# A change to a kernel

A Trainium2 kernel in raw Bass. Each change is traced through the code before it is run; then its result is given, and at the end why.

## The inputs

From the reference program:

~~~python
kernel_name = 'mk_xattn_ffn_d2_seqx_r4_f62a4c'
~~~

The reference program's inputs, by name, type and shape:

~~~text
x: float32 [8, 256, 256]
ctx_1024: float32 [8, 256, 256]
mask_BxSxS2_bf0: bool [8, 256, 256]
L0_xattn_Wq: float32 [256, 256]
L0_xattn_bq: float32 [256]
L0_xattn_Wk: float32 [256, 256]
L0_xattn_bk: float32 [256]
L0_xattn_Wv: float32 [256, 256]
L0_xattn_bv: float32 [256]
L0_xattn_Wo: float32 [256, 256]
L0_xattn_bo: float32 [256]
L0_xattn_rel_k_table: float32 [33, 16]
L0_xattn_rel_v_table: float32 [33, 16]
L0_ffn_W_router: float32 [256, 4]
L0_ffn_W1: float32 [4, 256, 1024]
L0_ffn_b1: float32 [4, 1024]
L0_ffn_Wo: float32 [1024, 256]
L0_ffn_bo: float32 [256]
L0_ffn_ln_gamma: float32 [256]
L0_ffn_ln_beta: float32 [256]
L1_xattn_Wq: float32 [256, 256]
L1_xattn_Wk: float32 [256, 256]
L1_xattn_Wv: float32 [256, 256]
L1_xattn_Wout: float32 [256, 256]
L1_xattn_b_out: float32 [256]
L1_ffn_weight: float32 [256, 256]
~~~

## The kernel

This version passes the check below. Parts that the changes do not touch are left out, as marked.

~~~python
from contextlib import ExitStack
import numpy as np
import concourse.bass as bass
from concourse import mybir
F32 = mybir.dt.float32
BF16 = mybir.dt.bfloat16
U8 = mybir.dt.uint8
ALU = mybir.AluOpType
ACT = mybir.ActivationFunctionType
AX = mybir.AxisListType
P = 128
B, S, D = 8, 256, 256
H = 16
DK = D // H
T = S // P
C = D // P
E, I = 4, 1024
IC = I // P
R = 16
NREL = 2 * R + 1
XLO = -(P + R)
XN = 2 * (P + R)
# ... lines 23 to 27 left out
QPART = [0, 0, 1, 0, 2, 1]
KPART = [0, 1, 0, 2, 0, 1]
STACK = len(QPART) * DK
# ... lines 31 to 37 stand in the diff
    "ctxT_psum": 1, "ctxT_sbuf": 1, "xT_psum": 1, "xT_sbuf": 1, "q_psum": 1, "k_psum": 1, "v_psum": 1, "v_sbuf": 4,
    "f32_ready": 3, "part1": 3, "resid": 3, "part2": 3, "part3": 3,
# ... lines 40 to 46 stand in the diff
    "logits": 1, "route": 4, "onehot": 1, "ohT_psum": 3, "ohT_sbuf": 1, "x_expert": E, "h_psum": IC // 2, "gelu": IC // 2,
    "ffn_psum": 1, "ffn_sum": 1, "ffn_scale": 2, "x2_ready": 1,
    "q_psum": 1, "k_psum": 1, "v_psum": 1, "v_sbuf": 2,
    "f32_ready": 2, "part1": 2, "resid": 2, "part2": 2, "part3": 2,
    "k_written": 16, "q_written": 16, "q_stacked": 96, "k_stacked": 96,
    "mask_loaded": 16, "mask_scaled": 1, "mask_ready": T,
    "scores": PAIRS, "masked": PAIRS, "negmax": PAIRS, "exped": 2 * PAIRS, "wT_psum": SLOTS, "wT_sbuf": SLOTS,
    "weighed": PAIRS, "inverted": T, "rinv": T, "oT": 1, "y_psum": 1, "x3_ready": 1,
    "amax": 3, "zq": 3, "aq": 1, "aT_psum": 1, "aT_sbuf": 1, "bit_psum": 1, "out_sbuf": 1, "stored": 16,
}
def attention_steps(thread):
    out = []
# ... lines 59 to 81 stand in the diff
    out = [("P", "load", 0)]
    groups, started, last = list(BESIDE), False, False
    for step in attention_steps("A"):
        out.append(("A",) + step)
        out += [("B",) + s for s in FFN_START.get(step, [])]
        started = started or step == ("S", 4)
        last = last or step == ("S", PAIRS - 1)
# ... lines 89 to 108 stand in the diff
        def sb(name, shape, dt=F32):
            return stack.enter_context(nc.sbuf_tensor(name, shape, dt))
        def dram(name, shape, dt=F32):
            return nc.dram_tensor(name, shape, dt, kind="Internal").ap()
# ... lines 113 to 117 left out
        wr = sb("wr", [P, C, E])
        w1 = sb("w1", [P, E, C, I])
# ... lines 120 to 122 left out
        rows = sb("rows", [P, 8, D])
        BV_D, BV_O0, BV_O1, BO0, BF_, GAMMA, BETA, BO1 = range(8)
        chb = sb("chb", [P, 6, C])
# ... lines 126 to 131 left out
        b1p = low_rows[0:3 * E, :].bitcast(BF16)[:, 0:I]
        EC0 = 2 * R
        EC = low_rows[EC0:EC0 + R, :].rearrange("p (t h s) -> p t h s", t=T, h=H)
# ... lines 135 to 141 left out
        V2 = sb("V2", [P, 2, T, H, 2 * DK])
        ET = sb("ET", [P, T, H, P])
        Y = sb("Y", [P, T, D])
# ... lines 145 to 150 stand in the diff
        MA = sb("MA", [P, T, S])
        V2B = sb("V2B", [P, T, H, 2 * DK])
        q1_mem = sb("q1_mem", [P, 2048])
# ... lines 154 to 160 left out
        W = sb("W", [P, W_RING, 2, S])
# ... lines 162 to 164 left out
        SM = wt_mem[:, 1024:2048].rearrange("p (a h s) -> p a h s", a=2, h=2)
        RT = sb("RT", [P, T, C, P])
        RV = sb("RV", [P, H, 2 * R])
        OT = sb("OT", [P, C, S])
# ... lines 169 to 188 left out
        room_a = [split_room(et_mem, 0), split_room(et_mem, 7 * C * S // 2), split_room(wt_mem[:, :], 2048)]
        room_b = [split_room(q1_mem[:, :], 0)] * 2
# ... lines 191 to 198 left out
        rv_scr = dram("rv_scr", (T, H, DK, P))
        relv_small = dram("relv_small", (3, NREL, DK))
        relv_pad = dram("relv_pad", (3, XN, DK))
        sems = {("A", n): new_sem("a_" + n) for n in PER_A}
        sems.update({("B", n): new_sem("b_" + n) for n in PER_B})
        PER = {k: (PER_A if k[0] == "A" else PER_B)[k[1]] for k in sems}
# ... lines 205 to 207 left out
        w_loaded, aux_loaded, const_made = new_sem("w_loaded"), new_sem("aux_loaded"), new_sem("const_made")
# ... lines 209 to 214 left out
        def sig(ins, thread, name, by=1):
            ins.then_inc(sems[sem_of(thread, name)], by)
            raised[sem_of(thread, name)] += by
        def waiter(eng, it, off, carrier=None):
            def wait(thread, *names, n=None):
                for name in names:
                    key = sem_of(thread, name)
                    per = PER[key]
                    value = (off + SHIFT[thread] + (1 if key[0] == "B" else 0)) * per + (per if n is None else n)
                    assert n is None or 0 < n <= per, (key, n)
                    if isinstance(it, int):
                        if 0 <= it + off + SHIFT[thread] < B:
                            eng.wait_ge(sems[key], it * per + value)
                    else:
                        assert value > 0, (key, value)
                        eng.wait_ge(sems[key], it * per + value)
                        if carrier is not None:
                            eng.nop().then_inc(carrier, 1)
# ... lines 233 to 243 left out
        rk = k1f[0:DK, 0:NREL]
        rkd = k1f[0:DK, 64:64 + 3 * NREL].rearrange("p (a b) -> p a b", a=3)
# ... lines 246 to 248 left out
        rv3 = Z[0:NREL, 0, 0:3 * DK].rearrange("p (a d) -> p a d", a=3)
        rvb = Z[0:NREL, 1, 0:2 * DK].rearrange("p (a d) -> p a d", a=2)
        rvrow = OT[:, 0, 0:2 * DK].rearrange("p (a d) -> p a d", a=2)
        b1v = [et_mem[0:E, i * I:(i + 1) * I] for i in range(2)]
        b1bf = [QS[0:E, 4 * i:4 * i + 4, :].rearrange("p h s -> p (h s)") for i in range(3)]
        wb = CTB[:, :, :]
        wbq = XTB[:, :, :]
        wbbf = AQ
# ... lines 257 to 263 stand in the diff
            eng.wait_ge(setup_dve, 1)
            eng.wait_ge(wtr_sbuf, 8)
        @block.sync
        def _(sp):
            for m, w in enumerate([Wq0, Wk0, Wv0, Wo0, Wq1, Wk1, Wv1, Wo1]):
                sp.dma_start(WST[:, m, :, :], w.rearrange("(o p) d -> p o d", p=P)).then_inc(w_loaded, 16)
            sp.dma_start(wb, Wb.rearrange("(o p) d -> p o d", p=P)).then_inc(w_loaded, 16)
            sp.wait_ge(rel_step, 1)
            for a in range(3):
                sp.dma_start(relv_small[a], rv3[:, a, :]).then_inc(rel_dma, 16)
            sp.wait_ge(rel_dma, 48)
            low, mid = -R - XLO + 1, NREL - 2
            for a in range(3):
                sp.dma_start(relv_pad[a, 0:low, :], relv_small[a, 0:1, :].broadcast_to([low, DK])).then_inc(rel_dma, 16)
                sp.dma_start(relv_pad[a, low:low + mid, :], relv_small[a, 1:1 + mid, :]).then_inc(rel_dma, 16)
                sp.dma_start(relv_pad[a, low + mid:XN, :], relv_small[a, NREL - 1:NREL, :].broadcast_to([XN - low - mid, DK])).then_inc(rel_dma, 16)
            sp.wait_ge(rel_dma, 48 + 144)
            def toeplitz(a, first, n):
                return bass.AP(relv_pad.tensor, (a * XN + first) * DK, [[DK, P], [1, n * DK]])
            sp.dma_start(relv_d[:, :, :].rearrange("p s d -> p (s d)"), toeplitz(0, -(P - 1) - XLO, P + 1)).then_inc(relv_tab, 16)
            sp.dma_start(relv_o[:, 0, :, :].rearrange("p s d -> p (s d)"), toeplitz(1, 1 - XLO, R + 1)).then_inc(relv_tab, 16)
            sp.dma_start(relv_o[:, 1, :, :].rearrange("p s d -> p (s d)"), toeplitz(2, -(P + R - 1) - XLO, R + 1)).then_inc(relv_tab, 16)
            sp.wait_ge(relk_done, 1)
            for j, part in enumerate(KPART):
                sp.dma_start(relk_st[j * DK:(j + 1) * DK, :, :], rkP[part]).then_inc(relv_tab, 16)
            for i in range(3):
                sp.dma_start(b1p[i * E:(i + 1) * E, :], b1bf[i]).then_inc(relv_tab, 16)
            sp.wait_ge(relv_tab, 16 * 12)
            def body(it, off, steps, with_a):
                wait = waiter(sp, it, off, sync_passed)
# ... lines 294 to 298 left out
                def write(thread, kind, room, dst, o, done):
                    wait(thread, "part2", "part3", n=o + 1)
                    if o < 2 or thread == "B":
                        wait({"P": "A", "B": "b"}[thread], kind + "_stacked")
                    sig(sp.dma_start(dst.rearrange("i g p t -> p (i g) t"), room[2].rearrange("p i g t -> p (i g) t")), thread, done, 16)
                def stack_up(thread, kind, src, dst):
                    for j, part in enumerate(QPART if kind == "q" else KPART):
                        sig(sp.dma_start(dst[j * DK:(j + 1) * DK, :, :], src[part].rearrange("g (h d) t -> d (g h) t", d=DK)), thread, kind + "_stacked", 16)
                for thread, step, n in steps:
                    if (thread, step) == ("P", "load"):
                        wait("A", "xT_psum")
# ... lines 310 to 316 stand in the diff
                        for v in range(T):
                            wait("P", f"k{v}_written")
                            stack_up("P", "k", scr["A"]["k"][v], KS[:, v, :, :])
                    elif (thread, step) == ("P", "q_stack"):
                        wait("P", "q_written")
                        stack_up("P", "q", scr["A"]["q"], QS[:, :, :])
                    elif (thread, step) == ("A", "R") and n % 4 == 3:
                        qt = n // 4
                        wait("A", "relv_sbuf", n=qt + 1)
                        if qt == 0:
                            wait("a", "relv_loaded")
# ... lines 328 to 342 stand in the diff
                            wait("B", "k_written")
                            wait("B", "h_psum")
# ... lines 345 to 347 left out
                    elif (thread, step) == ("B", "bit"):
                        wait("B", "out_sbuf")
                        sig(sp.dma_start(tiles(batch_of(out, "B")), FB[:, :, :]), "B", "stored", 16)
            iterations(sp, body)
            sp.wait_ge(sems["B", "stored"], (1 + B) * 16)
        @block.gpsimd
        def _(pool):
            G = nc.gpsimd
            G.memset(ident[:, :], 0.0).then_inc(const_made, 1)
            G.memset(ones, 1.0).then_inc(const_made, 1)
            G.memset(halfs[:, :], -0.5).then_inc(const_made, 1)
            G.memset(V2[:, :, :, :, :], 0.0).then_inc(const_made, 1)
            G.memset(V2B[:, :, :, :], 0.0).then_inc(const_made, 1)
            pool.wait_ge(const_made, 5)
            G.memset(EC, 0.0).then_inc(const_made, 1)
            pool.wait_ge(const_made, 6)
            G.affine_select(out=ident[:, :], in_=ident[:, :], compare_op=ALU.not_equal, fill=1.0, base=0,
                            pattern=[[-1, P]], channel_multiplier=1).then_inc(const_made, 1)
            pool.wait_ge(const_made, 7)
            G.tensor_copy(ident_bf[:, :], ident[:, :]).then_inc(const_made, 1)
# ... lines 368 to 387 stand in the diff
            pool.wait_ge(const_made, CONSTS)
            for n, times in PER_B.items():
                pool.nop().then_inc(sems["B", n], times)
            pool.nop().then_inc(batches_setup, 1)
            setup_over(pool)
            def body(it, off, steps, with_a):
                wait = waiter(pool, it, off)
                def power(thread, n):
                    m = small[thread]
                    wait(thread, "stats", n=4 * (n + 1))
                    sig(G.tensor_tensor(m["rs"][:, :], m["ve"][:, :], halfs[:, :], ALU.pow), thread, "rstd")
                def carry():
                    G.tensor_tensor(hold[:, :], halfs[:, 0:1], halfs[:, 1:2], ALU.add)
                def add_row(dst, src, row):
                    return G.tensor_tensor(dst[:, :, :], src[:, :, :], rows[:, row:row + 1, :].broadcast_to([P, T, D]), ALU.add)
                for thread, step, n in steps:
                    if step == "stats":
# ... lines 405 to 410 stand in the diff
                        sig(add_row(XO, X, BO0), "P", "base")
                    elif (thread, step) == ("A", "copy"):
# ... lines 413 to 415 left out
                        sig(G.tensor_copy(CTB[:, :, :], CTT[:, :, :]), "A", "ctx_copied")
                    elif (thread, step) == ("B", "ffn_xT"):
                        wait("B", "xn_ready", n=1)
                        wait("b", "stored")
                        sig(add_row(FB, XNB, BF_), "B", "ffn_base")
                    elif (thread, step) == ("B", "ffn_end"):
                        wait("B", "x2_ready")
                        sig(add_row(FB, Z, BO1), "B", "base")
                    elif (thread, step) == ("B", "mask") and n == 1:
# ... lines 425 to 427 left out
                        sig(G.tensor_scalar(MA[:, :, :], MK[:, :, :], MASKED, None, ALU.mult), "B", "mask_scaled")
                        wait("B", "mask_scaled")
                        carry()
                        for t in range(T):
                            sig(G.affine_select(out=MA[:, t, :], in_=MA[:, t, :], compare_op=ALU.is_ge, fill=MASKED,
                                                base=t * P, pattern=[[-1, S]], channel_multiplier=1), "B", "mask_ready")
            iterations(pool, body)
# ... lines 435 to 440 stand in the diff
            setup_over(act)
# ... lines 442 to 453 stand in the diff
                    nk = S if thread == "A" or qt else P
                    wait(thread, "negmax", n=p + 1)
# ... lines 456 to 460 left out
                    elif p == 0:
                        wait(other, "wT_psum")
                        wait("b", "rinv")
                    for i in range(2):
                        h = 2 * p + i
                        src = bank(p % 2)[:, i * S:i * S + nk] if thread == "A" else SM[:, p % 2, i, 0:nk]
                        sig(A.activation(W[:, p % W_RING, i, 0:nk], src, ACT.Exp, bias=m["nm"][:, h:h + 1],
                                         scale=1.0 if thread == "A" else DK ** -0.5,
                                         accum_out=m["sums"][:, qt, h % H:h % H + 1]), thread, "exped")
                for thread, step, n in steps:
# ... lines 471 to 474 left out
                    elif (thread, step) == ("P", "xT"):
                        wait("P", "xT_psum")
                        wait("A", "q_psum")
                        sig(A.activation(XT[:, :, :], halves(6), ACT.Copy), "P", "xT_sbuf")
                    elif (thread, step) == ("P", "f32") and n == 0:
                        wait("P", "q_psum")
                        wait("A", "scores")
                        for g in range(C):
                            ins = A.activation(room_a[0][0][:, g, :], halves(6)[:, g, :], ACT.Identity, bias=chb[:, 0, g:g + 1])
                        sig(ins, "P", "f32_ready")
                    elif (thread, step) == ("P", "f32"):
                        v = n - 1
                        wait("P", "k_psum")
                        if v == 1:
                            wait("A", "relv_psum", "pv_psum")
                        for g in range(C):
                            for kt in range(T):
# ... lines 492 to 499 stand in the diff
                            wait("P", "q_written", "k0_written")
                        if n < 8:
                            sig(A.activation(ET[:, n // 4, :, (n % 4) * 32:(n % 4 + 1) * 32],
                                             bank(7 - n % 2).rearrange("p (q h) -> p h q", h=H), ACT.Copy), "P", "rel_sbuf")
                        else:
                            for t in range(T):
                                at = R if t == 0 else 0
                                sig(A.activation(EC[:, t, :, at:at + R],
                                                 bank(7)[EC0:EC0 + R, t * 256:(t + 1) * 256].rearrange("p (q h) -> p h q", h=H), ACT.Copy), "P", "rel_sbuf")
                    elif (thread, step) == ("A", "S"):
                        exponentials("A", n)
                    elif (thread, step) == ("A", "R") and n % 4 == 3:
                        qt = n // 4
                        wait("A", "relv_psum", n=qt + 1)
                        if qt == 0:
                            wait("a", "relv_written")
                        else:
                            wait("A", "relv_written", n=64)
                        sig(A.activation(RV[:, :, :], bank(RVB).rearrange("p (q h) -> p h q", h=H), ACT.Copy), "A", "relv_sbuf")
                    elif (thread, step) == ("B", "ffn_xT"):
                        wait("B", "xT_psum", n=1)
                        wait("b", "q_psum")
                        sig(A.activation(XTB[:, :, :], halves(6), ACT.Copy), "B", "xT_sbuf")
                    elif (thread, step) == ("B", "gelu"):
# ... lines 524 to 526 left out
                        sig(A.activation(GT[:, 2 * n:2 * n + 2, :], bank(6 + n % 2).rearrange("p (i s) -> p i s", i=2), ACT.Gelu), "B", "gelu")
                    elif (thread, step) == ("B", "l1_xT"):
                        wait("B", "xT_psum", n=2)
                        wait("B", "x_expert", "logits")
                        sig(A.activation(XTB[:, :, :], halves(7), ACT.Copy), "B", "xT_sbuf")
                    elif (thread, step) == ("B", "l1_f32"):
                        if n == 0:
                            wait("B", "k_psum", "ffn_psum")
# ... lines 535 to 542 stand in the diff
        @block.vector
        def _(dve):
            V = nc.vector
# ... lines 546 to 551 left out
            after(V.tensor_tensor(rv3[:, 1, :], rv3[:, 0, :], rvb[:, 1, :], ALU.subtract))
            V.tensor_tensor(rv3[:, 2, :], rv3[:, 0, :], rvb[:, 0, :], ALU.subtract).then_inc(rel_step, 1)
            bvh = rows[:, BV_D, :].rearrange("p (h d) -> p h d", h=H)
# ... lines 555 to 590 left out
            def body(it, off, steps, with_a):
                wait = waiter(dve, it, off)
                other = "A" if with_a else "b"
                def stats(thread, n, src, eps):
                    m = small[thread]
                    for t in range(T):
                        ins = V.bn_stats(m["st6"][:, t, :], src[:, t, :])
                    sig(ins, thread, "stats")
                    wait(thread, "stats", n=4 * n + 1)
# ... lines 600 to 602 left out
                    sig(ins, thread, "stats", 2)
                    wait(thread, "stats", n=4 * n + 3)
                    sig(V.tensor_scalar(m["ve"][:, :], m["mv"][:, :, 1], eps, None, ALU.add), thread, "stats")
                def normed(thread, n, src, dst):
                    m = small[thread]
                    wait(thread, "rstd", n=n + 1)
# ... lines 609 to 620 stand in the diff
                    sv = bank(p % 2).rearrange("p (h s) -> p h s", h=2)
                    if thread == "A":
                        sig(V.tensor_reduce(nm[:, 2 * p:2 * p + 2], sv, AX.X, ALU.max, negate=True), thread, "negmax")
                        return
                    qt = p // QPAIRS
# ... lines 626 to 628 left out
                    elif p == 0:
                        wait("B", "mask_ready")
                        if with_a:
                            wait("A", "relv_psum", "pv_psum")
# ... lines 633 to 640 left out
                    sig(V.tensor_scalar(nm[:, 2 * p:2 * p + 2], mx[:, 2 * p:2 * p + 2], -(DK ** -0.5), None, ALU.mult), "B", "negmax")
                def probs_T(thread, p):
# ... lines 643 to 645 left out
                    src = bank(PW0 + slot(p) % 2).rearrange("p (h k q) -> p k h q", h=2, k=T)[:, 0:nk, :, :]
                    if thread == "A":
                        if p == 0:
                            wait("a", "relv_psum", "pv_psum")
                            wait("b", "weighed", "exped")
                            wait("A", "k1_written")
                        elif p == QPAIRS:
                            wait("A", "relv_psum", "pv_psum", n=1)
                        sig(V.tensor_copy(WT_[:, 0:nk, 2 * hp:2 * hp + 2, :], src), "A", "wT_sbuf")
# ... lines 655 to 659 left out
                        sig(V.tensor_copy(WTB[:, p % 2, 0:nk, :, :], src), "B", "wT_sbuf")
                def inverse(thread, qt):
                    m = small[thread]
                    wait(thread, "exped", n=(qt + 1) * H)
                    if qt:
                        wait(thread, "wT_psum", n=INV_SLOT[0] + 1)
# ... lines 666 to 668 left out
                    else:
                        wait(other, "wT_psum")
# ... lines 671 to 677 left out
                    wait(thread, "wT_psum", n=INV_SLOT[qt] + 1)
                    sig(V.tensor_copy(RT[:, qt, :, :], bank(PW0 + INV_SLOT[qt] % 2)[:, 0:D].rearrange("p (g q) -> p g q", g=C)), thread, "wT_sbuf")
                po = bank(PO).rearrange("p (t g q) -> p g t q", t=T, g=C)
                ot = OT[:, :, :].rearrange("p g (t q) -> p g t q", t=T)
                rt = RT[:, :, :, :].rearrange("p t g q -> p g t q")
                for thread, step, n in steps:
# ... lines 684 to 686 left out
                    elif (thread, step) == ("P", "normed"):
                        wait("P", "ctxT_psum")
                        normed("P", 0, X, CT)
                    elif (thread, step) == ("P", "v"):
                        wait("P", "v_psum")
                        wait("A", "pv_psum")
                        vp = bank(5).rearrange("p (k h a d) -> p k h a d", k=T, a=2, d=DK)
                        for a in range(2):
                            for var in range(2):
                                dst = V2[:, var, :, :, :].rearrange("p k (h a) d -> p k h a d", a=2)[:, :, :, a, a * DK:(a + 1) * DK]
                                first, last = (BV_D, BV_D) if var == 0 else (BV_O0, BV_O1)
                                row = rows[:, first:last + 1, :].rearrange("p k (h a d) -> p k h a d", a=2, d=DK)[:, :, :, a, :]
# ... lines 699 to 717 stand in the diff
                        sig(V.tensor_tensor(Y[:, :, :], halves(RVB), XO[:, :, :], ALU.add), "A", "x1_ready")
                    elif (thread, step) == ("B", "stats"):
                        if n == 0:
                            wait("a", "x1_ready")
                        stats("B", n, (Y, None, Z, Z)[n], LN_EPS)
                    elif (thread, step) == ("B", "normed"):
                        if n == 0:
                            wait("b", "aq")
                        normed("B", n, (Y, None, Z, Z)[n], XNB)
# ... lines 727 to 730 left out
                        sig(V.tensor_reduce(lmax[:, :], lp, AX.X, ALU.max), "B", "route")
# ... lines 732 to 736 left out
                        sig(V.tensor_tensor(lg[:, :, :], lg[:, :, :], firsts[:, :, :], ALU.mult), "B", "route")
                        wait("B", "route", n=3)
                        sig(V.tensor_reduce(lmax[:, :], lg[:, :, :], AX.X, ALU.max), "B", "route")
# ... lines 740 to 748 left out
                            sig(V.tensor_copy(ohT[:, :], bank(6)[0:3 * E, 0:S // 2].bitcast(BF16)), "B", "ohT_sbuf")
# ... lines 750 to 753 left out
                            sig(V.tensor_tensor(XE[:, 2 * n + e, :, :], XTB[:, :, :], bank(7 - n).rearrange("p (e s) -> p e s", e=2)[:, e:e + 1, :].broadcast_to([P, C, S]), ALU.mult), "B", "x_expert")
                    elif (thread, step) == ("B", "ffn_sum"):
                        wait("B", "ffn_psum", "ffn_base")
                        sig(V.tensor_tensor(XNB[:, :, :], halves(6), FB[:, :, :], ALU.add), "B", "ffn_sum")
                        wait("B", "ffn_sum")
                        stats("B", 1, XNB, FFN_EPS)
                    elif (thread, step) == ("B", "ffn_end"):
                        normed("B", 1, XNB, XNB)
                        wait("B", "xn_ready", n=2)
                        sig(V.tensor_tensor(XNB[:, :, :], XNB[:, :, :], rows[:, GAMMA:GAMMA + 1, :].broadcast_to([P, T, D]), ALU.mult), "B", "ffn_scale")
                        wait("B", "ffn_scale", n=1)
                        sig(V.tensor_tensor(XNB[:, :, :], XNB[:, :, :], rows[:, BETA:BETA + 1, :].broadcast_to([P, T, D]), ALU.add), "B", "ffn_scale")
                        wait("B", "ffn_scale", n=2)
                        sig(V.tensor_tensor(Z[:, :, :], Y[:, :, :], XNB[:, :, :], ALU.add), "B", "x2_ready")
                        wait("B", "x2_ready")
                    elif (thread, step) == ("B", "l1_v"):
                        wait("B", "v_psum")
                        wait("b", "weighed")
                        vp = bank(6).rearrange("p (k h a d) -> p k h a d", k=T, a=2, d=DK)
# ... lines 773 to 780 stand in the diff
                        sig(V.tensor_tensor(ot, po, rt, ALU.mult), "B", "oT")
                    elif (thread, step) == ("B", "l1_output"):
                        wait("B", "y_psum", "base")
                        sig(V.tensor_tensor(Z[:, :, :], halves(5), FB[:, :, :], ALU.add), "B", "x3_ready")
                        wait("B", "x3_ready")
                    elif (thread, step) == ("B", "quantise"):
                        wait("B", "xn_ready")
                        sig(V.tensor_reduce(am[:, 0, :], XNB[:, :, :], AX.X, ALU.max, apply_absolute_value=True), "B", "amax")
                        wait("B", "amax", n=1)
                        sig(V.tensor_scalar(am[:, 0, :], am[:, 0, :], BIT_EPS, None, ALU.add), "B", "amax")
                        wait("B", "amax", n=2)
                        V.reciprocal(am[:, 1, :], am[:, 0, :])
                        sig(V.tensor_scalar(am[:, 2, :], am[:, 0, :], wscale[:, :], 1.0 / 127.0, ALU.mult, ALU.mult), "B", "amax")
# ... lines 794 to 798 left out
                        sig(V.tensor_scalar(XNB[:, :, :], XNB[:, :, :], 127.0, -128.0, ALU.min, ALU.max), "B", "zq")
                        wait("B", "zq", n=2)
                        sig(V.tensor_scalar(XNB[:, :, :], XNB[:, :, :], ROUND, None, ALU.add), "B", "zq")
                        wait("B", "zq", n=3)
                        sig(V.tensor_scalar(AQ, XNB[:, :, :], -ROUND, None, ALU.add), "B", "aq")
                    elif (thread, step) == ("B", "bit_T"):
                        wait("B", "aT_psum")
                        sig(V.tensor_copy(AQT, bank(5)[:, 0:D].bitcast(BF16).rearrange("p (c s) -> p c s", c=C)), "B", "aT_sbuf")
# ... lines 807 to 813 left out
        def _(pe):
# ... lines 815 to 833 left out
            def body(it, off, steps, with_a):
                wait = waiter(pe, it, off)
                other = "A" if with_a else "b"
# ... lines 837 to 880 left out
                def probs_T(thread, p):
                    qt = p // QPAIRS
                    at = slot(p)
                    wait(thread, "exped", n=2 * (p + 1))
                    if at >= 2:
                        wait(thread, "wT_sbuf", n=at - 1)
                    elif thread == "A":
                        wait("a", "wT_sbuf")
                        wait("b", "wT_sbuf")
                    else:
                        wait(other, "wT_sbuf")
                    for i in range(2):
                        for kt in range(T if thread == "A" or qt else 1):
                            ins = TE.transpose(bank(PW0 + at % 2)[:, (i * T + kt) * P:(i * T + kt + 1) * P], W[:, p % W_RING, i, kt * P:(kt + 1) * P], ident[:, :])
                    sig(ins, thread, "wT_psum")
                def weigh_values(thread, p):
                    qt, hp = p // QPAIRS, p % QPAIRS
                    wait(thread, "wT_sbuf", n=slot(p) + 1)
# ... lines 899 to 905 stand in the diff
                    nk = T if thread == "A" or qt else 1
                    g, row = hp // 4, 32 * (hp % 4)
                    ps = bank(PO)[row:row + 32, qt * D + g * P:qt * D + (g + 1) * P]
                    for i in range(2):
                        h = 2 * hp + i
# ... lines 911 to 918 left out
                    elif hp == QPAIRS - 1:
                        sig(ins, "A", "pv_psum")
# ... lines 921 to 936 left out
                def inverse_T(thread, qt):
                    at = INV_SLOT[qt]
                    wait(thread, "rinv", n=qt + 1)
                    wait(thread, "wT_sbuf", n=at - 1)
# ... lines 941 to 944 left out
                for thread, step, n in steps:
# ... lines 946 to 948 left out
                        transpose_tiles(CT, 6, "P", "ctxT_psum")
# ... lines 950 to 952 left out
                    elif (thread, step) == ("P", "v"):
                        wait("A", "x1_ready")
# ... lines 955 to 957 left out
                        transpose_tiles(CT, 6, "P", "xT_psum")
# ... lines 959 to 992 left out
                    elif (thread, step) == ("A", "output"):
                        wait("A", "oT", "relv_sbuf")
# ... lines 995 to 1000 left out
                        transpose_tiles(XNB, 6, "B", "xT_psum")
# ... lines 1002 to 1020 left out
                    elif (thread, step) == ("B", "up"):
# ... lines 1022 to 1024 left out
                        elif n % 4 == 0 and n >= 8:
                            wait("B", "gelu", n=n // 4 - 1)
# ... lines 1027 to 1034 left out
                    elif (thread, step) == ("B", "down"):
                        wait("B", "gelu", n=max(3, n + 1))
# ... lines 1037 to 1041 left out
                    elif (thread, step) == ("B", "l1_k"):
                        wait("B", "gelu")
                        wait("a", "ctx_copied")
                        project_T(5, CTB, 7, "B", "k_psum")
                    elif (thread, step) == ("B", "l1_v"):
                        wait("B", "ffn_sum")
# ... lines 1048 to 1051 left out
                        transpose_tiles(XNB, 7, "B", "xT_psum")
# ... lines 1053 to 1055 left out
                    elif (thread, step) == ("B", "l1_output"):
                        wait("B", "oT")
                        wait("P", "v_sbuf")
                        wait("A", "x1_ready")
# ... lines 1060 to 1082 left out
def kernel(**inputs):
# ... lines 1084 to 1087 left out
    for name in _INS:
        a = np.ascontiguousarray(inputs[name])
        arrays[f"in_{name}"] = a
        args.append(nc.dram_tensor(f"in_{name}", a.shape, mybir.dt.from_np(a.dtype), kind="ExternalInput").ap())
    args.append(nc.dram_tensor("out", (B, S, D), F32, kind="ExternalOutput").ap())
    _program(nc, *args)
    return run_bass_kernel_spmd(nc, [arrays], core_ids=[0]).results[0]["out"]
~~~

## The check

Each version is built for the chip and then run in the instruction-level simulator with its race detector on. The run must end, and the outputs must be finite and agree with the reference within bounds. A version can fail by a data race, a semaphore race, a deadlock, NaN or inf, wrong values, a read of memory that it has not written, or a refusal by the build. The simulator fills memory that was never written with NaN and refuses most reads of bytes that still belong to an earlier tile. The race detector takes semaphore waits and drains, with what follows from them, as order. Queue order serves between TensorE's matmuls and transposes, except in the row-tile case below; on another engine it does not order a compute instruction's write after an earlier compute instruction's read, whatever the distance. It also counts as data races, when nothing orders them, two engines on one PSUM bank and 32-partition quadrant, reads included; two matmuls from different row tiles of one tiling mode into one bank and quadrant; and two Pool instructions in which different Q7 cores both read or both write the same 16 partitions, the cores being counted from each operand's start partition. A wait on an engine's compute instruction covers its earlier compute instructions. Most reads of SBUF or PSUM bytes last written under another tensor's name are refused, padding included.

## Change 1, to the kernel above

~~~diff
--- before.py
+++ after.py
@@ -31,7 +31,8 @@
 PAIRS = 16
 QPAIRS = PAIRS // T
 SLOTS = PAIRS + T
-INV_SLOT = [QPAIRS + 1, SLOTS - 1]
+INV_AFTER = QPAIRS + 3
+INV_SLOT = [INV_AFTER + 1, SLOTS - 1]
 W_RING = 3
 PER_A = {
     "x_loaded": 16, "ctx_loaded": 16, "stats": 4, "rstd": 1, "xn_ready": 1, "base": 1, "ctx_copied": 1,
@@ -40,7 +41,7 @@
     "q_written": 16, "k0_written": 16, "k1_written": 16, "q_stacked": 96, "k_stacked": 192, "rel_psum": 9, "rel_sbuf": 9 + T - 1,
     "scores": PAIRS, "negmax": PAIRS, "exped": 2 * PAIRS, "wT_psum": SLOTS, "wT_sbuf": SLOTS, "pv_psum": T, "rinv": T,
     "relv_psum": T, "relv_sbuf": T, "relv_written": T * 64, "relv_loaded": T * 16,
-    "o_sum": 1, "oT": 1, "y_psum": 1, "x1_ready": 1,
+    "unloaded": 1, "relv_scaled": 1, "oT": 1, "y_psum": 1, "x1_ready": 1,
 }
 PER_B = {
     "stats": 4 * 4, "rstd": 4, "xn_ready": 4, "ffn_base": 1, "base": 1, "xT_psum": 2, "xT_sbuf": 2,
@@ -59,23 +60,25 @@
     for p in range(PAIRS):
         out.append(("S", p))
         if p == QPAIRS + 2 and thread == "A":
-            out += [("W", p - 3)] + [("R", j) for j in range(4)] + [("T", p - 2), ("I", 0)]
+            out += [("W", p - 3)] + [("R", j) for j in range(4)] + [("T", p - 2)]
             continue
         out += [("T", p - 2)] if p >= 2 else []
+        out += [("I", 0)] if p - 2 == INV_AFTER else []
         out += [("W", p - 3)] if p >= 3 else []
-        out += [("I", 0)] if p == QPAIRS + 2 else []
     out += [("T", PAIRS - 2), ("W", PAIRS - 3), ("T", PAIRS - 1), ("W", PAIRS - 2), ("W", PAIRS - 1)]
     return out + ([("R", 4 + j) for j in range(4)] if thread == "A" else []) + [("I", 1)]
 FFN_START = {("S", 0): [("mask", 0), ("stats", 0), ("normed", 0)], ("S", 1): [("ffn_xT", 0)], ("S", 2): [("router", 0)],
              ("T", 1): [("onehot_T", 0), ("experts", 0)], ("S", 4): [("experts", 1), ("mask", 1)]}
 BESIDE = [[("B", "up", n)] + ([("B", "gelu", n // 4 - 1)] if n % 4 == 0 and n else []) for n in range(2 * IC)]
-BESIDE += [[("B",) + s for s in group] for group in (
-    [("down", 0), ("gelu", 3)], [("down", 1)], [("down", 2)], [("down", 3), ("l1_k", 0)], [("ffn_sum", 0), ("l1_v", 0), ("l1_f32", 0)],
-    [("ffn_end", 0)], [("l1_parts", 0)], [("stats", 2)], [("normed", 2)], [("l1_stack", 0), ("l1_xT", 0)])]
-BESIDE += [[("A", "copy", 0), ("P", "ctxT", 0)], [("B", "l1_q", 0), ("P", "stats", 0)], [("B", "l1_f32", 1), ("P", "normed", 0)],
-           [("B", "l1_parts", 1), ("P", "xT", 0)], [("P", "q", 0)], [("B", "l1_stack", 1)],
-           [("P", "f32", 0)], [("P", "parts", 0)], [("P", "k", 0)], [("P", "f32", 1)], [("P", "q_stack", 0), ("P", "parts", 1)]]
-LATER = [("P", "parts", 2), ("P", "k_stack", 0), ("P", "v", 0)]
+BESIDE += [
+    [("B", "down", 0), ("B", "gelu", 3)], [("B", "down", 1)], [("B", "down", 2)], [("B", "down", 3), ("B", "l1_k", 0)],
+    [("B", "ffn_sum", 0), ("B", "l1_v", 0)], [("B", "l1_f32", 0)], [("B", "ffn_end", 0), ("B", "part1", 0)], [("B", "resid", 0)],
+    [("B", "part2", 0), ("B", "stats", 2)], [("B", "part3", 0), ("B", "normed", 2)], [("A", "copy", 0)], [("B", "l1_stack", 0), ("B", "l1_xT", 0)],
+    [("P", "ctxT", 0), ("P", "stats", 0)], [("B", "l1_q", 0), ("P", "normed", 0)], [("B", "l1_f32", 1)], [("P", "xT", 0), ("B", "part1", 1)],
+    [("B", "resid", 1)], [("P", "q", 0), ("B", "part2", 1)], [("B", "part3", 1)], [("P", "f32", 0)], [("B", "l1_stack", 1), ("P", "k", 0)],
+    [("P", "part1", 0)], [("P", "resid", 0), ("P", "f32", 1)], [("P", "part2", 0)], [("P", "part1", 1), ("P", "part3", 0)], [("P", "resid", 1)],
+    [("P", "q_stack", 0), ("P", "part2", 1)], [("P", "part3", 1)]]
+LATER = [[("P", "part1", 2)], [("P", "resid", 2)], [("P", "part2", 2)], [("P", "part3", 2), ("P", "v", 0)], [("P", "k_stack", 0), ("P", "base", 0)]]
 RELATIVE = [("P", "rel", n) for n in range(9)]
 def order(with_a, with_b, with_prep):
     there = {"A": with_a, "B": with_b, "P": with_prep}
@@ -89,20 +92,25 @@
         if started and groups and (last or groups[0] != [("P", "f32", 0)]):
             out += groups.pop(0)
     out += [s for group in groups for s in group]
-    out += [("P", "f32", 2)] + RELATIVE[:2]
-    rest = LATER + RELATIVE[2:]
+    out += [("A", "unload", 0), ("A", "relv_load", 0), ("P", "f32", 2)] + RELATIVE[:2]
+    rest = LATER[:3] + [[s] for s in RELATIVE[2:5]] + LATER[3:] + [[s] for s in RELATIVE[5:]]
     steps = [("B", "l1_" + s, n) for s, n in attention_steps("B")]
-    for at, step in enumerate(steps):
+    for step in steps:
         out.append(step)
-        if at == 1:
-            out += [("A", "finish", 0), ("A", "output", 0), ("P", "base", 0)]
+        if step[1:] == ("l1_S", 2):
+            out.append(("A", "scale", 0))
+        elif step[1:] == ("l1_S", 4):
+            out.append(("A", "finish", 0))
+        elif step[1:] == ("l1_S", 5):
+            out.append(("A", "output", 0))
         if step[1] == "l1_S" and step[2] > 0 and rest:
-            out.append(rest.pop(0))
+            out += rest.pop(0)
+    rest = [s for group in rest for s in group]
     out += [("B", "l1_finish", 0), ("B", "l1_output", 0)]
     out += [("B", s, n) for s, n in [("stats", 3), ("normed", 3), ("quantise", 0), ("bit_T", 0), ("bit", 0)]] + rest
     return [s for s in out if there[s[0]]]
 def slot(n_pair):
-    return n_pair + (1 if n_pair > QPAIRS else 0)
+    return n_pair + (1 if n_pair > INV_AFTER else 0)
 def _program(nc, x, ctx_in, mask, Wq0, bq0, Wk0, bk0, Wv0, bv0, Wo0, bo0, relk, relv,
              Wr, W1, b1, Wf, bf, gamma, beta, Wq1, Wk1, Wv1, Wo1, bo1, Wb, out):
     with ExitStack() as stack:
@@ -145,6 +153,7 @@
         Z = sb("Z", [P, T, D])
         FB = sb("FB", [P, T, D])
         XNB = sb("XNB", [P, T, D])
+        RVC = XNB[:, :, :]
         XTB = sb("XTB", [P, C, S])
         CTB = sb("CTB", [P, C, S])
         MK = sb("MK", [P, T, S], U8)
@@ -257,7 +266,7 @@
         ones = W[:, 0, 0, 0:P]
         WST = wt_mem[:, :].rearrange("p (m o d) -> p m o d", m=8, o=C)
         block = stack.enter_context(nc.Block())
-        AUX = 16 * (6 + 2 * (2 + P // DK) + 2 * C + 4)
+        AUX = 16 * (6 + 2 * 3 + 2 + 4)
         CONSTS = 7 + 1 + T * E
         def setup_over(eng):
             eng.wait_ge(batches_setup, 1)
@@ -310,7 +319,7 @@
                         sig(sp.dma_start(CT[:, :, :], tiles(batch_of(ctx_in, "P"))), "P", "ctx_loaded", 16)
                         wait("A", "base")
                         sig(sp.dma_start(X[:, :, :], tiles(batch_of(x, "P"))), "P", "x_loaded", 16)
-                    elif (thread, step) == ("P", "parts"):
+                    elif (thread, step) == ("P", "part3"):
                         kind, v = [("q", 0), ("k", 0), ("k", 1)][n]
                         write("P", kind, room_a[n], scr["A"]["k"][v] if kind == "k" else scr["A"]["q"], n, ("q_written", "k0_written", "k1_written")[n])
                     elif (thread, step) == ("P", "k_stack"):
@@ -328,15 +337,15 @@
                         for j in range(4):
                             sig(sp.dma_start(rv_scr[qt].rearrange("h d q -> d h q")[:, :, j * 2 * R:(j + 1) * 2 * R],
                                              RV[2 * R * j:2 * R * j + DK, :, :]), "A", "relv_written", 16)
-                        wait("A", "relv_written", n=64 * (qt + 1))
-                        if qt == 0:
-                            wait("a", "y_psum")
-                            wait("b", "y_psum")
-                        sig(sp.dma_start(OT[:, :, qt * P:(qt + 1) * P], rv_scr[qt].rearrange("(g h) d q -> (h d) g q", g=C)), "A", "relv_loaded", 16)
+                    elif (thread, step) == ("A", "relv_load"):
+                        wait("A", "relv_written")
+                        wait("B", "xT_psum")
+                        for qt in range(T):
+                            sig(sp.dma_start(RVC[:, :, qt * P:(qt + 1) * P], rv_scr[qt].rearrange("(g h) d q -> (h d) g q", g=C)), "A", "relv_loaded", 16)
                     elif (thread, step) == ("B", "mask") and n == 0:
                         wait("b", "mask_scaled")
                         sig(sp.dma_start(MK[:, :, :], tiles(batch_of(mask, "B"))), "B", "mask_loaded", 16)
-                    elif (thread, step) == ("B", "l1_parts"):
+                    elif (thread, step) == ("B", "part3"):
                         write("B", "kq"[n], room_b[n], scr["B"]["k"][0] if n == 0 else scr["B"]["q"], n, "kq"[n] + "_written")
                     elif (thread, step) == ("B", "l1_stack"):
                         if n == 0:
@@ -368,20 +377,6 @@
             for t in range(T):
                 for e in range(E):
                     G.memset(firsts[:, t, e:e + 1], float(E - e)).then_inc(const_made, 1)
-            for a, r in enumerate([0, NREL - 1]):
-                pool.dma_start(rvrow[:, a, :], relv[r].partition_broadcast(P)).then_inc(aux_loaded, 16)
-                pool.dma_start(rvb[:, a, :], relv[r].partition_broadcast(NREL)).then_inc(aux_loaded, 16)
-                for h in range(P // DK):
-                    pool.dma_start(chb[h * DK:(h + 1) * DK, 2 + a, 0:1], relk[r].rearrange("(d o) -> d o", o=1)).then_inc(aux_loaded, 16)
-            pool.dma_start(rk, relk.rearrange("r d -> d r"), allow_slow_non_contiguous=True).then_inc(aux_loaded, 16)
-            pool.dma_start(rv3[:, 0, :], relv).then_inc(aux_loaded, 16)
-            pool.dma_start(b1v[0], b1).then_inc(aux_loaded, 16)
-            for g in range(C):
-                for a, b_ in enumerate([bq0, bk0]):
-                    pool.dma_start(chb[:, a, g:g + 1], b_[g * P:(g + 1) * P].rearrange("(p o) -> p o", o=1)).then_inc(aux_loaded, 16)
-            for row, src in [(BV_D, bv0), (BO0, bo0), (BF_, bf), (GAMMA, gamma), (BETA, beta), (BO1, bo1)]:
-                pool.dma_start(rows[:, row, :], src.partition_broadcast(P)).then_inc(aux_loaded, 16)
-            pool.dma_start(wr[:, :, :], Wr.rearrange("(c p) e -> p c e", p=P)).then_inc(aux_loaded, 16)
             pool.dma_start(w1[:, :, :, :], W1.rearrange("e (c p) i -> p e c i", p=P)).then_inc(big_loaded, 16)
             pool.dma_start(wf[:, :, :], Wf.rearrange("(i p) d -> p i d", p=P)).then_inc(big_loaded, 16)
             pool.wait_ge(aux_loaded, AUX)
@@ -405,6 +400,10 @@
                         power(thread, n)
                     elif (thread, step) == ("B", "ffn_sum"):
                         power("B", 1)
+                    elif (thread, step) == ("A", "scale"):
+                        wait("A", "relv_loaded", "wT_sbuf")
+                        sig(G.tensor_tensor(RVC.rearrange("p g (t q) -> p g t q", t=T), RVC.rearrange("p g (t q) -> p g t q", t=T),
+                                            RT[:, :, :, :].rearrange("p t g q -> p g t q"), ALU.mult), "A", "relv_scaled")
                     elif (thread, step) == ("P", "base"):
                         wait("P", "x_loaded")
                         wait("A", "x1_ready")
@@ -435,6 +434,18 @@
         @block.scalar
         def _(act):
             A = nc.scalar
+            act.dma_start(rk, relk.rearrange("r d -> d r"), allow_slow_non_contiguous=True).then_inc(aux_loaded, 16)
+            act.dma_start(rv3[:, 0, :], relv).then_inc(aux_loaded, 16)
+            for a, r in enumerate([0, NREL - 1]):
+                act.dma_start(rvb[:, a, :], relv[r].partition_broadcast(NREL)).then_inc(aux_loaded, 16)
+                act.dma_start(rvrow[:, a, :], relv[r].partition_broadcast(P)).then_inc(aux_loaded, 16)
+                act.dma_start(chb[:, 2 + a, 0:1], bass.AP(relk.tensor, r * DK, [[0, P // DK], [1, DK], [1, 1]])).then_inc(aux_loaded, 16)
+            act.dma_start(b1v[0], b1).then_inc(aux_loaded, 16)
+            for a, b_ in enumerate([bq0, bk0]):
+                act.dma_start(chb[:, a, :], b_.rearrange("(g p) -> p g", p=P), allow_slow_non_contiguous=True).then_inc(aux_loaded, 16)
+            for row, src in [(BV_D, bv0), (BO0, bo0), (BF_, bf), (GAMMA, gamma), (BETA, beta), (BO1, bo1)]:
+                act.dma_start(rows[:, row, :], src.partition_broadcast(P)).then_inc(aux_loaded, 16)
+            act.dma_start(wr[:, :, :], Wr.rearrange("(c p) e -> p c e", p=P)).then_inc(aux_loaded, 16)
             for m in range(8):
                 act.wait_ge(wtr_psum, m + 1)
                 A.activation(wT[:, m, :, :], halves(m % 4), ACT.Copy).then_inc(wtr_sbuf, 1)
@@ -442,12 +453,14 @@
             def body(it, off, steps, with_a):
                 wait = waiter(act, it, off)
                 other = "A" if with_a else "b"
-                def parts(thread, room, o):
-                    full, resid, part = room
-                    wait(thread, "f32_ready", n=o + 1)
-                    sig(A.activation(part[:, 0, :, :], full, ACT.Copy), thread, "part1")
-                    wait(thread, "resid", n=o + 1)
-                    sig(A.activation(part[:, 1, :, :], resid, ACT.Copy), thread, "part2")
+                def cut(thread, step, o):
+                    full, resid, part = (room_a if thread == "P" else room_b)[o]
+                    if step == "part1":
+                        wait(thread, "f32_ready", n=o + 1)
+                        sig(A.activation(part[:, 0, :, :], full, ACT.Copy), thread, "part1")
+                    else:
+                        wait(thread, "resid", n=o + 1)
+                        sig(A.activation(part[:, 1, :, :], resid, ACT.Copy), thread, "part2")
                 def exponentials(thread, p):
                     m = small[thread]
                     qt = p // QPAIRS
@@ -492,8 +505,8 @@
                                 col = 1 if kt == v else (5 if kt > v else 4)
                                 ins = A.activation(room_a[n][0][:, g, kt * P:(kt + 1) * P], halves(6)[:, g, kt * P:(kt + 1) * P], ACT.Identity, bias=chb[:, col, g:g + 1])
                         sig(ins, "P", "f32_ready")
-                    elif (thread, step) == ("P", "parts"):
-                        parts("P", room_a[n], n)
+                    elif step in ("part1", "part2"):
+                        cut(thread, step, n)
                     elif (thread, step) == ("P", "rel"):
                         wait("P", "rel_psum", n=n + 1)
                         if n == 0:
@@ -535,8 +548,6 @@
                         else:
                             wait("B", "q_psum", "k_written")
                         sig(A.activation(room_b[n][0], halves(7), ACT.Copy), "B", "f32_ready")
-                    elif (thread, step) == ("B", "l1_parts"):
-                        parts("B", room_b[n], n)
                     elif (thread, step) == ("B", "l1_S"):
                         exponentials("B", n)
             iterations(act, body)
@@ -609,12 +620,14 @@
                     for t in range(T):
                         ins = V.tensor_scalar(dst[:, t, :], src[:, t, :], m["mv"][:, t, 0:1], m["rs"][:, t:t + 1], ALU.subtract, ALU.mult)
                     sig(ins, thread, "xn_ready")
-                def parts(thread, room, o):
-                    full, resid, part = room
-                    wait(thread, "part1", n=o + 1)
-                    sig(V.tensor_tensor(resid, full, part[:, 0, :, :], ALU.subtract), thread, "resid")
-                    wait(thread, "part2", n=o + 1)
-                    sig(V.tensor_tensor(part[:, 2, :, :], resid, part[:, 1, :, :], ALU.subtract), thread, "part3")
+                def cut(thread, step, o):
+                    full, resid, part = (room_a if thread == "P" else room_b)[o]
+                    if step == "resid":
+                        wait(thread, "part1", n=o + 1)
+                        sig(V.tensor_tensor(resid, full, part[:, 0, :, :], ALU.subtract), thread, "resid")
+                    else:
+                        wait(thread, "part2", n=o + 1)
+                        sig(V.tensor_tensor(part[:, 2, :, :], resid, part[:, 1, :, :], ALU.subtract), thread, "part3")
                 def largest(thread, p):
                     nm = small[thread]["nm"]
                     wait(thread, "scores", n=p + 1)
@@ -699,19 +712,22 @@
                                 if var == 0:
                                     row = row.broadcast_to([P, T, H // 2, DK])
                                 sig(V.tensor_tensor(dst, vp[:, :, :, a, :], row, ALU.add), "P", "v_sbuf")
-                    elif (thread, step) == ("P", "parts"):
-                        parts("P", room_a[n], n)
+                    elif step in ("resid", "part3"):
+                        cut(thread, step, n)
                     elif step == "S" or step == "l1_S":
                         largest(thread, n)
                     elif step == "T" or step == "l1_T":
                         probs_T(thread, n)
                     elif step == "I" or step == "l1_I":
                         inverse(thread, n)
+                    elif (thread, step) == ("A", "unload"):
+                        wait("A", "pv_psum", "wT_sbuf")
+                        wait("b", "y_psum")
+                        wait("a", "y_psum")
+                        sig(V.tensor_tensor(ot, po, rt, ALU.mult), "A", "unloaded")
                     elif (thread, step) == ("A", "finish"):
-                        wait("A", "pv_psum", "wT_sbuf", "relv_loaded")
-                        sig(V.tensor_tensor(ot, po, ot, ALU.add), "A", "o_sum")
-                        wait("A", "o_sum")
-                        sig(V.tensor_tensor(ot, ot, rt, ALU.mult), "A", "oT")
+                        wait("A", "relv_scaled", "unloaded")
+                        sig(V.tensor_tensor(OT[:, :, :], OT[:, :, :], RVC, ALU.add), "A", "oT")
                     elif (thread, step) == ("A", "output"):
                         wait("A", "y_psum", "base")
                         wait("B", "x2_ready")
@@ -773,8 +789,6 @@
                         for a in range(2):
                             dst = V2B[:, :, :, :].rearrange("p k (h a) d -> p k h a d", a=2)[:, :, :, a, a * DK:(a + 1) * DK]
                             sig(V.tensor_copy(dst, vp[:, :, :, a, :]), "B", "v_sbuf")
-                    elif (thread, step) == ("B", "l1_parts"):
-                        parts("B", room_b[n], n)
                     elif (thread, step) == ("B", "l1_finish"):
                         wait("B", "weighed", "wT_sbuf")
                         wait(other, "y_psum")
@@ -899,7 +913,7 @@
                     if p == 0:
                         wait(thread, "v_sbuf")
                         if thread == "A":
-                            wait("a", "o_sum")
+                            wait("a", "unloaded")
                             wait("b", "oT")
                         else:
                             wait(other, "oT")
~~~

### Trace

1. Hunks in order.
- `INV_AFTER = QPAIRS + 3` = 11, `INV_SLOT` = [12, 17].
- PER_A: `o_sum` out; `unloaded`, `relv_scaled` in, 1 each.
- `attention_steps`: I(0) follows T(11), in both threads.
- BESIDE and LATER: the parts steps are split into part1, resid, part2, part3.
- `order`: `unload` and `relv_load` go before the B attention; `scale` after l1_S 2, `finish` after l1_S 4, `output` after l1_S 5. `slot` uses INV_AFTER.
- `RVC = XNB[:, :, :]`.
- `AUX` is recounted.
- SP: part3 writes; the relv load goes to RVC in a step of its own.
- Pool: the aux DMAs leave; `scale` multiplies RVC by RT.
- ACT: the aux DMAs arrive; `cut`.
- DVE: `cut`; `unload` (po*rt into OT); `finish` (OT+RVC).
- PE: weigh_values of A at p = 0 waits on `unloaded` of "a".

2. Slots. QPAIRS = 8, SLOTS = 18. slot(0..11) = 0..11, slot(12) = 13, slot(15) = 16; the inverses take 12 and 17. Each number is used once. The steps at p = 13 are S13, T11, I0, W10, so slot 12 is issued right after slot 11. `inverse_T` waits for `wT_sbuf` n = 11, and the DVE copy is the 13th. The numbering agrees with issue order. At p = 10, A takes the special branch without I; p-2 == 11 arises only at p = 13, once. The end list still holds I(1).

3. AUX. The ACT list has rk, rv3, 2*(rvb, rvrow, chb), b1v, two biases, six rows, and wr: 1+1+6+1+2+6+1 = 18. The constant is 6+6+2+4 = 18. It agrees. The chb load takes a source with dims [8],[16],[1] against a destination of [128, 1]; both hold 128 elements. Whether the builder accepts unequal shapes is not shown, so a small risk of refusal stays. Plain loads from ACT are an HWDGE use the Trainium skill's DMA page allows; no cast is visible.

4. RVC is XNB. Could the DMA overwrite XNB while B still needs it? `relv_load` has `wait("B", "xT_psum")`, the full 2, which means the l1_xT transposes of XNB are finished. Those in turn follow the `normed` writes. The previous readers on Pool (`add_row(FB, XNB, BF_)`) are covered through `ffn_base`, for which DVE waits in ffn_sum. The next writer of XNB is `normed("B", 3)` on DVE, after `wait("B", "x3_ready")`, DVE's own signal raised later than finish's read. That covers the write after read. The Pool update lies between `relv_loaded` and `relv_scaled`, and both are waited for.

5. rv_scr: written at R with `wait("a", "relv_loaded")` when qt is 0, read after `wait("A", "relv_written")`, 128 in all. Closed by those two lines.

6. RT. Pool reads it in scale; B overwrites RT[:, 0] at slot 12, from DVE, after l1_S 13. DVE's finish at l1_S 4 holds `wait("A", "relv_scaled", "unloaded")`, earlier in its queue. Both reads are done by then.

7. OT. unload waits `y_psum` of "b" and of "a", the last PE readers of OT. finish waits `unloaded` before updating in place. B's l1_finish waits `y_psum` of A. Ordered.

8. Output and base. The rest list pops at l1_S 1: part1; 2: resid; 3: part2; 4, 5, 6: rel 2, 3, 4; 7: part3 and v; 8: k_stack and base. output comes at l1_S 5, before v, and v on PE waits `x1_ready`. Base on Pool also waits `x1_ready`. The positions are consistent.

9. PO bank. A's sums sit in PO until `unload` has read them, and B's first weighing overwrites it. What does PE wait for there? In weigh_values at p = 0 the last branch, for B, is unchanged: `wait(other, "oT")`, with `other = "A" if with_a else "b"`. This protects PO but names `oT`, which `finish` now raises, not `unloaded`. So the place of W(0) against `finish` must be traced.

10. The B steps, from attention_steps("B"): S0; S1; S2, T0; S3, T1, W0; S4, T2, W1; S5. With the insertions: S2, [scale], T0, S3, T1, W0, S4, [finish], T2, W1, S5, [output]. Before the change, finish stood after `at == 1`, that is after S1 and well ahead of W0. Now it stands one step behind W0 and behind S4.

11. Each queue in an iteration with both A and B.
- PE: l1_S 3, l1_T 1, l1_W 0 (waits A `oT`), l1_S 4 (raises B `scores` number 5).
- DVE: l1_S 3, l1_T 1, l1_S 4, finish (raises A `oT`).

DVE at l1_S 4 calls `largest("B", 4)`, whose printed line is `wait(thread, "scores", n=p + 1)`, n = 5. Only four scores have been issued when PE reaches W0. PE cannot pass W0 without the current A `oT`; DVE cannot reach finish without the fifth score.

12. Could another route break the cycle? `oT` of A has one increment per iteration, by `sig(..., "A", "oT")` in finish, and the wait is for this iteration's A value, so the last iteration's count is one short. Could PE emit S4 ahead of W0? The PE dispatch for l1_S and l1_W is left out, but its loop is `for thread, step, n in steps`, in the same order. The Trainium skill's engine page lets PE pull only weight loads ahead of matmuls; a sequencer wait blocks what follows. Could W0 take a branch without the wait? thread is "B", p is 0, so it goes to the else. No escape is visible.

13. The iteration with A alone has no B steps and passes: finish is not inserted without l1 steps being generated, but `steps` is built always and filtered by `there`, so finish survives there and raises `oT`. The first iteration with both A and B meets the cycle, whatever the timing.

14. The cut split: part1 (ACT), resid (DVE), part2 (ACT), part3 (DVE, then the SP write) wait on one another by n = o+1, and BESIDE and LATER list them in that order for each o. `f32` of the same o precedes each part1. P's base follows x_loaded. Nothing faulty is found here.

15. Weighing. The buffer moves to XNB, RT and OT are all closed by waits. The remaining fault is certain on every schedule: PE at l1_W 0 waits for A's `oT`, DVE must first pass l1_S 4, and that needs PE's next scores. A small chance remains of a build refusal at the chb load's shape, or that the left-out PE dispatch orders the scores differently. The forecast is a hang in the first iteration that runs A beside B.

Verdict before the run: it deadlocks (chance of passing: 6 in 100).

### Result

The version deadlocked.

~~~text
DeadlockException: Deadlock detected!
simulate(): machine quiescent with 15 timeline(s) still parked — deadlock:
  Core 0: DVE waits for PE, PE waits for DVE.
  The program has branches, so an instruction said to be still to come may never run.
  Core 0: DVE is stuck at I-2059 (RegisterAlu, just before kernel.py:648): b_scores (Sem178) is 20 and must be >= 21. PE I-5211 (Matmult, kernel.py:888) adds 1 on each pass of its loop, and PE is stuck in that loop at I-5237; 47 more instructions would add to it.
  Core 0: PE is stuck at I-5237 (Matmult, kernel.py:930): a_oT (Sem140) is 1 and must be >= 2. DVE I-2068 (TensorTensor, kernel.py:730) would add 1, but comes 8 instructions after I-2059, where DVE is stuck; 1 more instruction would add to it.
  Core 0: PL is stuck at I-580 (TensorTensor, kernel.py:397): a_x1_ready (Sem142) is 1 and must be >= 2. DVE I-2084 (TensorTensor, kernel.py:734) would add 1, but comes 19 instructions after I-2059, where DVE is stuck; 1 more instruction would add to it.
  Core 0: ACT is stuck at I-1130 (EventSemaphore, just before kernel.py:480): b_negmax (Sem180) is 20 and must be >= 21. DVE I-2024 (TensorScala
~~~

## Trying a fix

Step 11 found this cycle: PE stands at B's first weighing with `a_oT` at 1 of 2, and DVE at `largest("B", 4)` with `b_scores` at 20 of 21. The wait guards the PO bank, whose last A read now raises `unloaded`.

~~~diff
--- before.py
+++ after.py
@@ -916,6 +916,8 @@
                             wait("a", "unloaded")
                             wait("b", "oT")
+                        elif with_a:
+                            wait("A", "unloaded")
                         else:
-                            wait(other, "oT")
+                            wait("b", "oT")
                     nk = T if thread == "A" or qt else 1
                     g, row = hp // 4, 32 * (hp % 4)
~~~

DVE issues `unload` before any B attention step, so PE can pass B's first weighing and issue the fifth score; the read of PO is still ordered before its overwrite. Without A, the wait stays on the previous B `oT`. `finish` and `output` then follow l1_S 4 and 5. The remaining risk is a race, hidden so far, around XNB, RT or left-out lines that relied on the later `oT`; the printed waits appear to cover those buffers. Chance of passing: 85 in 100.

The patched version passed the check.

The pass confirms that B's first weighing can wait on `unloaded` without a cycle, and that no race hidden behind the deadlock shows; the patched version was not run on a chip. The patch cures the fault: PO stays guarded by A's last read of it, and the new places of `scale`, `finish` and `output` are kept. It gives up nothing of the change. Putting `finish` back ahead of W0 would also break the cycle, but would give up its later place.

## Why change 1 failed

The rule comes from the code: each queue runs its steps in the printed order, so a wait may not rest on a signal whose engine first needs something that the waiter issues later. Before the change, `finish` stood after `at == 1`, ahead of W0, and that place protected the wait on `oT`. The same semaphore waits would hang a chip (not run); the Trainium skill's hang page names unsatisfiable waits as a cause.

The trace in hindsight. The forecast was right, and by the real cause. Steps 9 to 11 decided it and hold: the unchanged `oT` wait, the position of W0 before finish, and the two queues side by side. Step 13's claim that the iteration with A alone passes holds too. The doubt in step 3 about the chb load's shape is settled for the builder, and its values for the check: the patched version keeps that load and passed. Step 12's doubt about the left-out PE dispatch is settled by the first run, in which PE is stuck on A's `oT`. The trace named no second fault, and the patched version's run showed none.

To carry over. When a signalling step is split and its last half moved later in a shared step order, list every wait on the old signal, and check on each engine's queue that the signaller needs nothing issued after the waiter; a waiter that guards only the first half should wait for that half.
